# A change to a kernel

A Trainium2 kernel in Tile. Each change is traced through the code before it is run; then its result is given, and at the end why.

## The inputs

The reference program's inputs, by name, type and shape:

~~~text
x: float32 [4, 512, 512]
ctx_512: float32 [4, 512, 128]
L0_xattn_W_k: float32 [128, 128]
L0_xattn_b_k: float32 [128]
L0_xattn_ln_gamma: float32 [512]
L0_xattn_ln_beta: float32 [512]
L0_ffn_router_w: float32 [16, 512]
L0_ffn_e_bias: float32 [16]
L0_ffn_gate_up_proj: float32 [16, 384, 512]
L0_ffn_down_proj: float32 [16, 512, 192]
L0_ffn_shared_gate_w: float32 [192, 512]
L0_ffn_shared_up_w: float32 [192, 512]
L0_ffn_shared_down_w: float32 [512, 192]
L1_xattn_Wq: float32 [512, 512]
L1_xattn_Wkv_expand: float32 [1024, 128]
L1_xattn_Wout: float32 [512, 512]
L1_ffn_W1: float32 [2048, 512]
L1_ffn_W2: float32 [512, 2048]
~~~

## The kernel

This version passes the check below. Parts that the changes do not touch are left out, as marked.

~~~python
from contextlib import ExitStack, nullcontext
import itertools
import numpy as np
import concourse.bacc as bacc
import concourse.bass as bass
import concourse.tile as tile
from concourse import bass_utils, mybir
F32 = mybir.dt.float32
F16 = mybir.dt.float16
BF16 = mybir.dt.bfloat16
I32 = mybir.dt.int32
I16 = mybir.dt.int16
U32 = mybir.dt.uint32
AF = mybir.ActivationFunctionType
ALU = mybir.AluOpType
AX = mybir.AxisListType
PSUM = bass.MemoryType.PSUM
DRAM = bass.MemoryType.DRAM
P = 128
B = 4
S = 512
D = 512
C = 128
NT = 16
E = 16
TOPK = 4
I = 192
NBLK = 79
NMAIN = 72
PREP = 3
FILL = (4, 4)
LAG = 3
HOTV = 2
STEPS = NT + 10
STAGES = (("inv", 11), ("hot", 10), ("down", 9), ("h", 8), ("route", 8), ("up", 7), ("soft", 6), ("sim", 5), ("front", 0))
BANKS = {"f": ("f", 2), "s": ("f", 2), "tr": ("tr", 1), "h": ("d", 1), "u": ("u", 2), "d": ("d", 1)}
LOV = 1
LOM = 1
PRIO = {}
WSTB = 2
WS = 64.0
IWS = 1.0 / 64.0
class K:
    def __init__(self, tc, nc, a):
        self.tc, self.nc, self.a = tc, nc, a
    def split(self, hi, lo, src, scale=1.0):
        nc = self.nc
        if scale == 1.0:
            nc.scalar.copy(hi, src)
            nc.vector.tensor_tensor(lo, src, hi, ALU.subtract)
        else:
            nc.scalar.activation(hi, src, AF.Copy, scale=scale)
            nc.vector.scalar_tensor_tensor(lo, src, scale, hi, ALU.mult, ALU.subtract)
    def consts(self, pool, tmp):
        nc, a = self.nc, self.a
        self.idf = pool.tile([P, P], F32, name="idf")
        nc.sync.dma_start(self.idf, a["ident"])
        self.idh = pool.tile([P, P], F16, name="idh")
        nc.vector.tensor_copy(self.idh, self.idf)
        self.trib = pool.tile([P, P], BF16, name="trib")
        self.oneb = pool.tile([P, P], BF16, name="oneb")
        self.nhalf = pool.tile([P, 4], F32, name="nhalf")
        nc.vector.memset(self.oneb, 1.0)
        nc.vector.memset(self.nhalf, -0.5)
        self.onef = pool.tile([P, 32], F32, name="onef")
        nc.vector.memset(self.onef, 1.0)
        c = tmp.tile([P, 401], F32, name="con")
        nc.sync.dma_start(c, a["con"])
        nc.vector.tensor_copy(self.trib, c[:, 0:P])
        self.tric = pool.tile([E, E], F32, name="tric")
        nc.vector.tensor_tensor(self.tric, c[0:E, 0:E], self.idf[0:E, 0:E], ALU.add)
        self.iotah = pool.tile([P, 2 * P], F16, name="iotah")
        nc.vector.tensor_copy(self.iotah, c[:, P:3 * P])
        self.iota = pool.tile([P, E], F32, name="iota")
        nc.vector.tensor_copy(self.iota, c[:, P:P + E])
        self.tok = pool.tile([P, NT], F32, name="tok")
        nc.vector.tensor_copy(self.tok, c[:, 3 * P:3 * P + NT])
        self.iop = pool.tile([P, 1], F32, name="iop")
        nc.vector.tensor_copy(self.iop, c[:, 400:401])
        self.pad = pool.tile([P, 1], F32, name="pad")
        nc.vector.tensor_scalar(self.pad, self.iop, float(B * S + 1), None, ALU.add)
    def rsqrt(self, out, var, eps):
        n = var.shape[-1]
        self.nc.gpsimd.tensor_scalar(out, var, eps, None, ALU.add)
        self.nc.gpsimd.tensor_tensor(out, out, self.nhalf[:, 0:n], ALU.pow)
    def transpose4(self, psp, src, tag="tr", bufs=1):
        ps = psp.tile([P, 512], F32, name=tag, bufs=bufs)
        for k in range(4):
            self.nc.tensor.transpose(ps[:, k * P:(k + 1) * P], src[:, k * P:(k + 1) * P], self.idf)
        return ps
    def phase_a(self, wk, work, psp, prep, mid, front, w0_load, w1_load):
        nc, a = self.nc, self.a
        ld = nc.sync.dma_start
        self.T = {}
        self.fr, self.mid = front, mid
        self.load_x(0, work)
        w = self.wa = {}
        def weight(n, sh, src, pool=wk):
            w[n] = pool.tile(sh, F32, name=n)
            ld(w[n], src)
        weight("wk", [P, P], a["wkT"])
        weight("bk", [P, 1], a["bk"])
        self.load_x(1, work)
        self.load_x(2, work)
        weight("gam", [P, S], a["gamma"].broadcast_to([P, S]), mid)
        weight("bet", [P, S], a["beta"].broadcast_to([P, S]), mid)
        weight("eb", [P, E], a["ebias"].broadcast_to([P, E]))
        w["sgu"] = wk.tile([P, 4, 400], F32, name="sgu")
        w["sdw"] = wk.tile([P, 2, D], F32, name="sdw")
        zh = wk.tile([P, P], F16, name="zh")
        nc.gpsimd.memset(zh, 0.0)
        self.invp = psp.tile([P, 512], F32, name="inv", bufs=1)
        nc.tensor.matmul(self.invp[:, 0:2 * P], lhsT=zh, rhs=self.iotah, start=True, stop=False)
        self.cum = work.tile([P, 1, E], BF16, name="cum", bufs=3)
        nc.vector.memset(self.cum, 0.0)
        for j in range(STEPS):
            if j == 2:
                ld(w["sgu"], a["sgu"])
                ld(w["sdw"], a["sdn"])
            if j == 8:
                for d in self.acc:
                    ld(d[B * S:, :], a["zero"])
            for f, o in STAGES:
                if 0 <= j - o < NT:
                    self.prio(f, getattr(self, "a_" + f), j - o, work, psp)
            if j + 3 < NT:
                self.load_x(j + 3, work)
            for f in prep[PREP * j:PREP * (j + 1)]:
                self.prio("prep", f)
            if j == NT:
                w0_load()
            if j == NT + 6:
                w1_load()
        assert not any(k[0] in ("pq", "am") for k in self.T)
        for f in prep[PREP * STEPS:]:
            f()
    def prio(self, n, f, *args):
        d = PRIO.get(n, 0)
        self.tc.cur_priority -= d
        f(*args)
        self.tc.cur_priority += d
    def load_x(self, i, work):
        x = self.T["x", i] = self.fr.tile([P, D], F32, name="x", bufs=3)
        self.nc.sync.dma_start(x, self.a["x"][i // 4, i % 4 * P:(i % 4 + 1) * P, :])
        if i % 4 == 0:
            c = self.T["c", i // 4] = self.fr.tile([P, S], F32, name="cx", bufs=1)
            self.nc.sync.dma_start(c, self.a["ctxT"][i // 4])
    def bank(self, n):
        n, b = BANKS[n]
        return dict(name=n, bufs=b)
    def a_front(self, i, work, psp):
        nc, T, w = self.nc, self.T, self.wa
        mm = nc.tensor.matmul
        b, t = divmod(i, 4)
        x = T.pop(("x", i))
        mv = work.tile([P, 1, 2], F32, name="mva", bufs=4)
        self.stats(work, mv[:, 0, :], x, "a")
        rs, nb = self.norm_coef(work, mv, 1e-5, "a")
        if t == 0:
            ps = psp.tile([P, 512], F32, **self.bank("f"))
            mm(ps, lhsT=w["wk"], rhs=T.pop(("c", b)), start=True, stop=True)
            kT = T["kT", b] = self.mid.tile([P, S], F32, name="kT", bufs=2)
            nc.scalar.activation(kT, ps, AF.Identity, bias=w["bk"], scale=1.0)
            kv = T["kv", b] = self.fr.tile([P, 4, P], F32, name="kv", bufs=1)
            ps = self.transpose4(psp, kT, *self.bank("f").values())
            nc.scalar.copy(kv.rearrange("p k c -> p (k c)"), ps)
            T["pt", b] = self.fr.tile([P, 4, S], F32, name="pt", bufs=1)
        xn = self.fr.tile([P, D], F32, name="xn", bufs=2)
        nc.scalar.activation(xn, x, AF.Identity, bias=nb, scale=rs)
        ps = self.transpose4(psp, xn, *self.bank("f").values())
        pt = T["pt", b]
        nc.scalar.copy(pt[:, :, t * P:(t + 1) * P], ps.rearrange("p (k c) -> p k c", k=4))
        if t == 3:
            kv = T.pop(("kv", b))
            ps = psp.tile([P, 512], F32, **self.bank("f"))
            for k in range(4):
                mm(ps, lhsT=kv[:, k, :], rhs=pt[:, k, :], start=k == 0, stop=k == 3)
            oT = T["oT", b] = self.mid.tile([P, S], F32, name="oT", bufs=2)
            nc.scalar.copy(oT, ps)
    def a_sim(self, i, work, psp):
        nc, T = self.nc, self.T
        b, t = divmod(i, 4)
        sc = 512.0 ** -0.5
        xr = T["xr", i] = work.tile([P, D], F32, name="xr", bufs=3)
        nc.sync.dma_start(xr, self.a["x"][b, t * P:(t + 1) * P, :])
        ps = psp.tile([P, 512], F32, **self.bank("s"))
        nc.tensor.matmul(ps, lhsT=T["oT", b][:, t * P:(t + 1) * P], rhs=T["kT", b], start=True, stop=True)
        mv = work.tile([P, 1, 2], F32, name="mvb", bufs=4)
        self.stats(work, mv[:, 0, :], ps, "b")
        rs, nb = self.norm_coef(work, mv, 1e-6 / (sc * sc), "b")
        t1 = T["t1", i] = self.mid.tile([P, S], F32, name="t1", bufs=3)
        nc.scalar.activation(t1, ps, AF.Identity, bias=nb, scale=rs)
        nc.gpsimd.tensor_tensor(t1, t1, self.wa["gam"], ALU.mult)
    def a_soft(self, i, work, psp):
        nc, T = self.nc, self.T
        xr = T.pop(("xr", i))
        t1 = T.pop(("t1", i))
        mx = work.tile([P, 2], F32, name="mx", bufs=4)
        nc.vector.tensor_tensor_reduce(t1, t1, self.wa["bet"], -1.0, 3.0e38, ALU.add, ALU.min, accum_out=mx[:, 0:1])
        nc.scalar.activation(t1, t1, AF.Exp, bias=mx[:, 0:1], scale=-1.0, accum_out=mx[:, 1:2])
        ri = work.tile([P, 1], F32, name="ri", bufs=4)
        nc.vector.reciprocal(ri, mx[:, 1:2])
        nc.vector.scalar_tensor_tensor(xr, t1, ri, xr, ALU.mult, ALU.add)
        nc.sync.dma_start(self.acc[0][i * P:(i + 1) * P, :], xr)
        mv = work.tile([P, 1, 2], F32, name="mvc", bufs=4)
        self.stats(work, mv[:, 0, :], xr, "c")
        rs, nb = self.norm_coef(work, mv, 1e-5, "c")
        x1n = T["x1n", i] = work.tile([P, D], F32, name="x1n", bufs=3)
        nc.scalar.activation(x1n, xr, AF.Identity, bias=nb, scale=rs)
        nc.sync.dma_start(self.xnd[i * P:(i + 1) * P, 0:D], x1n)
    def a_up(self, i, work, psp):
        nc, T = self.nc, self.T
        ps = self.transpose4(psp, T.pop(("x1n", i)), *self.bank("tr").values())
        xt = work.tile([P, D], F32, name="xt", bufs=2)
        nc.scalar.copy(xt, ps)
        ps = psp.tile([P, 512], F32, **self.bank("u"))
        for k in range(4):
            nc.tensor.matmul(ps[:, 0:400], lhsT=xt[:, k * P:(k + 1) * P], rhs=self.wa["sgu"][:, k, :], start=k == 0, stop=k == 3)
        if i % 2 == 0:
            T["lg", i // 2] = work.tile([P, 2, E], F32, name="lg", bufs=2)
        nc.vector.tensor_scalar(T["lg", i // 2][:, i % 2, :], ps[:, 384:400], -1.0, 87.0, ALU.mult, ALU.min)
        th = work.tile([P, I], F32, name="th", bufs=1)
        nc.scalar.activation(th, ps[:, 0:I], AF.Tanh, scale=0.5)
        nc.vector.scalar_tensor_tensor(th, th, 1.0, ps[:, 0:I], ALU.add, ALU.mult)
        h = T["h", i] = work.tile([P, I], F32, name="h", bufs=2)
        nc.vector.scalar_tensor_tensor(h, ps[:, I:2 * I], 0.5, th, ALU.mult, ALU.mult)
    def a_h(self, i, work, psp):
        nc, T = self.nc, self.T
        h = T.pop(("h", i))
        ps = psp.tile([P, 2, P], F32, **self.bank("h"))
        nc.tensor.transpose(ps[:, 0, :], h[:, 0:P], self.idf)
        nc.tensor.transpose(ps[0:64, 1, :], h[:, P:I], self.idf)
        hs = T["hs", i] = work.tile([P, 2, P], F32, name="hs", bufs=2)
        nc.scalar.copy(hs[:, 0, :], ps[:, 0, :])
        nc.scalar.copy(hs[0:64, 1, :], ps[0:64, 1, :])
    def a_down(self, i, work, psp):
        nc, T = self.nc, self.T
        hs = T.pop(("hs", i))
        sdw = self.wa["sdw"]
        ps = psp.tile([P, 512], F32, **self.bank("d"))
        nc.tensor.matmul(ps, lhsT=hs[:, 0, :], rhs=sdw[:, 0, :], start=True, stop=False)
        nc.tensor.matmul(ps, lhsT=hs[0:64, 1, :], rhs=sdw[0:64, 1, :], start=False, stop=True)
        ys = work.tile([P, D], F32, name="ys", bufs=2)
        nc.scalar.copy(ys, ps)
        nc.sync.dma_start(self.acc[1][i * P:(i + 1) * P, :], ys)
    def a_route(self, i, work, psp):
        if i % 2:
            pj, qj = self.route(i - 1, self.T.pop(("lg", i // 2)), self.wa["eb"], work, psp)
            for t in range(2):
                self.T["pq", i - 1 + t] = [z[:, t * TOPK:(t + 1) * TOPK] for z in (pj, qj)]
            if i == NT - 1:
                for t in range(NT):
                    self.a_hot(t, work, psp)
                    self.a_inv(t, work, psp)
    def a_hot(self, i, work, psp):
        if ("pq", i) in self.T:
            pj, qj = self.T.pop(("pq", i))
            self.T["am", i] = self.hot(i, pj, work), qj
    def a_inv(self, i, work, psp):
        if ("am", i) in self.T:
            am, qj = self.T.pop(("am", i))
            self.invert(i, am, qj, work)
    def stats(self, work, mv, src, tag):
        st = work.tile([P, 6], F32, name="st" + tag, bufs=8)
        self.nc.vector.bn_stats(st, src)
        self.nc.vector.bn_aggr(mv, st)
    def norm_coef(self, work, mv, eps, tag):
        n = mv.shape[1]
        rs = work.tile([P, n], F32, name="rs" + tag, bufs=4)
        nb = work.tile([P, n], F32, name="nb" + tag, bufs=4)
        self.rsqrt(rs, mv[:, :, 1], eps)
        self.nc.vector.scalar_tensor_tensor(nb, mv[:, :, 0], -1.0, rs, ALU.mult, ALU.mult)
        return rs, nb
    def h_split(self, work, psp, h, hh, hl, tag, bufs):
        nc = self.nc
        ps = psp.tile([P, 512], F32, name=tag, bufs=bufs)
        nc.tensor.transpose(ps[:, 0:P], h[:, 0:P], self.idf)
        nc.tensor.transpose(ps[:, P:2 * P], h[:, P:2 * P], self.idf)
        self.split(hh.rearrange("p a c -> p (a c)"), hl.rearrange("p a c -> p (a c)"), ps[:, 0:2 * P])
    def gate(self, h, u, sil, scale):
        nc = self.nc
        nc.vector.scalar_tensor_tensor(h[:, 0:P], u[:, 0:P], scale, sil[:, 0:P], ALU.mult, ALU.mult)
        dup = lambda z: z[:, P:I].rearrange("p (o f) -> p o f", o=1).broadcast_to([P, 2, 64])
        nc.vector.scalar_tensor_tensor(h[:, P:2 * P].rearrange("p (o f) -> p o f", o=2), dup(u), scale, dup(sil), ALU.mult, ALU.mult)
    def down(self, ps, hh, hl, w0, w1, w2):
        mm = self.nc.tensor.matmul
        mm(ps, lhsT=hh[:, 0, :], rhs=w0, start=True, stop=False)
        mm(ps, lhsT=hl[:, 0, :], rhs=w0, start=False, stop=False)
        mm(ps, lhsT=hh[:, 0, :], rhs=w1, start=False, stop=False)
        mm(ps, lhsT=hh[:, 1, :], rhs=w2, start=False, stop=False)
        return mm(ps, lhsT=hl[0:64, 1, :], rhs=w2[0:64], start=False, stop=True)
    def prep_gu(self, st, e, i):
        h = self.guh[:, e].rearrange("p k c -> p (k c)")
        l = self.gul[:, e].rearrange("p k c -> p (k c)")
        s = slice(i * 512, (i + 1) * 512)
        f = st.tile([P, 512], F32, name="wst", bufs=WSTB)
        self.nc.sync.dma_start(f, self.a["gu"][e, :, s])
        self.split(h[:, s], l[:, s], f, WS)
    def prep_down(self, st, e):
        nc = self.nc
        w = st.tile([P, 3, D], F16, name="dst", bufs=2)
        f = st.tile([P, 2, D], F32, name="dwf", bufs=1)
        nc.sync.dma_start(f, self.a["dn"][e])
        if e % LOV:
            nc.scalar.activation(w[:, 0, :], f[:, 0, :], AF.Copy, scale=WS)
            nc.vector.scalar_tensor_tensor(w[:, 1, :], f[:, 0, :], WS, w[:, 0, :], ALU.mult, ALU.subtract)
        else:
            (nc.scalar.mul if LOM else nc.gpsimd.tensor_scalar_mul)(f[:, 0, :], f[:, 0, :], WS)
            nc.scalar.copy(w[:, 0, :], f[:, 0, :])
            nc.gpsimd.tensor_tensor(w[:, 1, :], f[:, 0, :], w[:, 0, :], ALU.subtract)
        nc.scalar.activation(w[:, 2, :], f[:, 1, :], AF.Copy, scale=WS)
        nc.vector.scalar_tensor_tensor(w[64:, 2, :], f[64:, 1, :], WS, w[64:, 2, :], ALU.mult, ALU.subtract)
        nc.sync.dma_start(self.dnd[:, :, e, :], w)
    def blocks(self, wk, work, psp):
        nc, a = self.nc, self.a
        iob = self.iop
        cumb = self.cum[:, 0, :]
        ps = psp.tile([P, 512], F32, name="sm", bufs=1)
        nc.tensor.matmul(ps[:, 0:E], lhsT=self.oneb, rhs=cumb, start=True, stop=True)
        nc.tensor.matmul(ps[0:E, E:E + 1], lhsT=cumb, rhs=self.oneb[:, 0:1], start=True, stop=True)
        bi = work.tile([P, E + 1], I32, name="bi")
        nc.vector.tensor_scalar(bi[:, 0:E], ps[:, 0:E], 63.5, 1.0 / 128.0, ALU.add, ALU.mult)
        nc.vector.tensor_scalar(bi[0:E, E:E + 1], ps[0:E, E:E + 1], 63.5, 1.0 / 128.0, ALU.add, ALU.mult)
        nbk = work.tile([P, E], F32, name="nbk")
        nc.vector.tensor_copy(nbk, bi[:, 0:E])
        n1 = work.tile([E, 1], F32, name="n1")
        nc.vector.tensor_copy(n1, bi[0:E, E:E + 1])
        tr = work.tile([E, E], BF16, name="tr16")
        nc.vector.tensor_scalar(tr, self.tric[0:E, 0:E], n1, None, ALU.mult)
        ps = psp.tile([P, 512], F32, name="sm", bufs=1)
        nc.tensor.matmul(ps[:, 0:E], lhsT=self.oneb[0:E, :], rhs=tr, start=True, stop=True)
        bend = work.tile([P, E], F32, name="bend")
        nc.vector.tensor_copy(bend, ps[:, 0:E])
        boff = work.tile([P, E], F32, name="boff")
        nc.vector.tensor_tensor(boff, bend, nbk, ALU.subtract)
        cmp = work.tile([P, E], F32, name="cmp")
        nc.vector.tensor_scalar(cmp, bend, iob, None, ALU.is_le)
        ebk = work.tile([P, 1], F32, name="ebk")
        nc.vector.tensor_reduce(ebk, cmp, AX.X, ALU.add)
        nc.vector.tensor_scalar(ebk, ebk, float(E - 1), None, ALU.min)
        ohb = work.tile([P, E], F32, name="ohb")
        nc.vector.tensor_scalar(ohb, self.iota, ebk, None, ALU.is_equal)
        q = work.tile([P, E], F32, name="q")
        v = work.tile([P, 2], F32, name="v")
# ... lines 345 to 347 left out
        dg = work.tile([P, 2, 80], BF16, name="dg", bufs=1)
        nc.vector.tensor_scalar(dg[:, 0, :], self.idf[:, 0:80], v[:, 1:2], None, ALU.mult)
        nc.vector.tensor_scalar(dg[:, 1, :], self.idf[:, 0:80], ebk, None, ALU.mult)
        inv = work.tile([P, 2 * P], F32, name="invs", bufs=1)
        nc.scalar.copy(inv, self.invp[:, 0:2 * P])
        ps = psp.tile([P, 512], F32, name="sm", bufs=1)
        nc.tensor.matmul(ps[:, 0:160], lhsT=self.oneb, rhs=dg.rearrange("p a c -> p (a c)"), start=True, stop=True)
        et = wk.tile([1, 80], I32, name="et")
        nc.vector.tensor_copy(et, ps[0:1, 80:160])
        self.ebc = wk.tile([P, 80], F32, name="ebc")
        nc.scalar.copy(self.ebc, ps[:, 80:160])
        sel = work.tile([P, 2, 80], F32, name="sel", bufs=1)
        for h in range(2):
            nc.vector.tensor_scalar(sel[:, h, :], ps[:, 0:80], -128.0 * h, self.iop, ALU.add, ALU.is_equal)
        ps = psp.tile([P, 512], F32, name="sm", bufs=1)
        for h in range(2):
            nc.tensor.matmul(ps[:, 0:80], lhsT=inv[:, h * P:(h + 1) * P], rhs=sel[:, h, :], start=h == 0, stop=h == 1)
        idx = wk.tile([P, 80], I32, name="idx")
        nc.vector.tensor_scalar(idx, ps[:, 0:80], -1.0, 0.0, ALU.add, ALU.max)
        t = work.tile([P, 80], F32, name="pd", bufs=1)
        nc.vector.tensor_scalar(t, ps[:, 0:80], 0.0, self.pad, ALU.is_equal, ALU.mult)
        dst = wk.tile([P, 80], I32, name="dst")
        nc.vector.scalar_tensor_tensor(dst, ps[:, 0:80], -1.0, t, ALU.add, ALU.add)
        self.et, self.idx, self.dst = et, idx, dst
        self.nblk = wk.tile([1, 1], I32, name="nblk")
        nc.vector.tensor_copy(self.nblk, bend[0:1, E - 1:E])
    def moe(self, gp, work, psp, lo, hi, fill=()):
        nc = self.nc
        st = {}
        def fetch(i):
            gx = gp.tile([P, D + E], F32, name="gx", bufs=4)
            nc.gpsimd.indirect_dma_start(
                out=gx, out_offset=None, in_=self.xnd,
                in_offset=bass.IndirectOffsetOnAxis(ap=self.idx[:, i:i + 1], axis=0),
                bounds_check=B * S - 1, oob_is_err=False)
            st["gx", i] = gx
        def turn(i):
            gx = st.pop(("gx", i))
            ps = self.transpose4(psp, gx, "tr", 2)
            du = work.tile([P, E], F32, name="du", bufs=2)
            wt = work.tile([P, 1], F32, name="wt", bufs=6)
            nc.vector.scalar_tensor_tensor(du, self.iota, self.ebc[:, i:i + 1], gx[:, D:D + E], ALU.is_equal, ALU.mult, accum_out=wt)
            st["wt", i] = wt
            xh = work.tile([P, D], F16, name="xh", bufs=3)
            xl = work.tile([P, D], F16, name="xl", bufs=3)
            self.split(xh, xl, ps)
            st["x", i] = xh, xl
        def up(i):
            xh, xl = st.pop(("x", i))
            with (self.tc.issue_after(st["mark", i - 2].ins) if i >= lo + 2 else nullcontext()):
                ev = nc.tensor.value_load(self.et[0:1, i:i + 1], min_val=0, max_val=E - 1)
            ps = psp.tile([P, 512], F32, name="gu", bufs=2)
# ... lines 400 to 406 left out
            sil = work.tile([P, I], F32, name="sil")
            nc.scalar.activation(sil, ps[:, 0:I], AF.Silu, scale=IWS)
            h = work.tile([P, 2 * P], F32, name="h")
            self.gate(h, ps[:, I:2 * I], sil, IWS)
            st["h", i] = h, ev
        def hturn(i):
            h, ev = st.pop(("h", i))
            hh = work.tile([P, 2, P], F16, name="hh")
            hl = work.tile([P, 2, P], F16, name="hl")
            self.h_split(work, psp, h, hh, hl, "ht", 1)
            st["hh", i] = hh, hl, ev
        def down(i):
            hh, hl, ev = st.pop(("hh", i))
            ps = psp.tile([P, 512], F32, name="y", bufs=2)
            w = [z[:, bass.ds(ev, 1), :].rearrange("p a c -> p (a c)") for z in self.dw]
            self.down(ps, hh, hl, w[0], w[1], w[2])
            y = work.tile([P, D], F32, name="ysb", bufs=3)
            wt = st.pop(("wt", i))
            if i % 2:
                nc.scalar.activation(y, ps, AF.Copy, scale=wt)
            else:
                nc.vector.tensor_scalar(y, ps, wt, None, ALU.mult)
            nc.gpsimd.indirect_dma_start(
                out=self.acc[i % 2], out_offset=bass.IndirectOffsetOnAxis(ap=self.dst[:, i:i + 1], axis=0),
                in_=y, in_offset=None, bounds_check=B * S + P - 1, oob_is_err=True, compute_op=ALU.add)
        for i in range(lo - 5, hi + 1):
            for f, o in ((fetch, 5), (turn, 2), (up, 1), (hturn, 0), (down, -1)):
                if lo <= i + o < hi:
                    f(i + o)
            if i % 4 == 0 and 0 <= i // 4 < len(fill):
                fill[i // 4]()
    def route(self, i, lg, eb, work, psp):
        nc = self.nc
        N = 2
        sg = work.tile([P, N, E], F32, name="sg", bufs=2)
        nc.scalar.activation(sg, lg, AF.Exp)
        nc.vector.tensor_scalar(sg, sg, 1.0, None, ALU.add)
        nc.vector.reciprocal(sg, sg)
        sb = work.tile([P, N, E], F32, name="sb", bufs=2)
        nc.vector.tensor_tensor(sb, sg, eb.rearrange("p (o e) -> p o e", o=1).broadcast_to([P, N, E]), ALU.add)
        ix = work.tile([P, N, 8], U32, name="ix", bufs=2)
        for t in range(N):
            m8 = work.tile([P, 8], F32, name="m8", bufs=4)
            nc.vector.max(m8, sb[:, t, :])
            nc.vector.max_index(ix[:, t, :], m8, sb[:, t, :])
        ef = work.tile([P, N, 4], F32, name="ef", bufs=2)
        nc.vector.tensor_copy(ef, ix[:, :, 0:4])
        oh = work.tile([P, 4 * N, E], BF16, name="oh", bufs=2)
        oh4 = oh.rearrange("p (t j) e -> p t j e", j=4)
        nc.vector.tensor_tensor(
            oh,
            ef.rearrange("p t (j o) -> p (t j) o", o=1).broadcast_to([P, 4 * N, E]),
            self.iota.rearrange("p (o e) -> p o e", o=1).broadcast_to([P, 4 * N, E]), ALU.is_equal)
        mk = work.tile([P, N, E], BF16, name="mk", bufs=2)
        with nc.allow_low_precision("0/1 counts are exact in bfloat16"):
            nc.vector.tensor_reduce(mk, oh.rearrange("p (t j) e -> p t e j", j=4), AX.X, ALU.add)
        ps = psp.tile([P, 512], F32, name="sm", bufs=1)
        ps = ps[:, 0:N * E].rearrange("p (t e) -> p t e", t=N)
        nc.tensor.matmul(ps, lhsT=self.trib, rhs=mk, start=True, stop=False)
        nc.tensor.matmul(ps, lhsT=self.oneb, rhs=self.cum.broadcast_to([P, N, E]), start=False, stop=False)
        nc.tensor.matmul(ps[:, 1, :], lhsT=self.oneb, rhs=mk[:, 0, :], start=False, stop=True)
        cum = work.tile([P, 1, E], BF16, name="cum", bufs=3)
        cu = work.tile([P, 1, E], BF16, name="cu", bufs=2)
# ... lines 470 to 472 left out
        tmp = work.tile([P, N, 4, E], F32, name="tmp", bufs=2)
        nc.vector.tensor_tensor(tmp, oh4, ps.rearrange("p t (o e) -> p t o e", o=1).broadcast_to([P, N, 4, E]), ALU.mult)
        rv = work.tile([P, 4 * N], F32, name="rv", bufs=2)
        nc.vector.tensor_reduce(rv, tmp, AX.X, ALU.add)
        ri = work.tile([P, 4 * N], I32, name="rki", bufs=2)
        nc.vector.tensor_scalar(ri, rv, -63.5, 1.0 / 128.0, ALU.add, ALU.mult)
        rh = work.tile([P, 4 * N], F32, name="rkh", bufs=2)
        nc.vector.tensor_copy(rh, ri)
        pj = work.tile([P, 4 * N], F32, name="pj", bufs=3)
        nc.vector.scalar_tensor_tensor(pj, rh, -128.0, rv, ALU.mult, ALU.add)
        qj = work.tile([P, 4 * N], F32, name="qj", bufs=3)
        nc.vector.scalar_tensor_tensor(qj, ef.rearrange("p t j -> p (t j)"), 16.0, rh, ALU.mult, ALU.add)
        gm = work.tile([P, N, E], F32, name="gm", bufs=2)
        nc.vector.tensor_tensor(gm, sg, mk, ALU.mult)
        cs = work.tile([P, N], F32, name="cs", bufs=2)
        nc.vector.tensor_reduce(cs, gm, AX.X, ALU.add)
        nc.vector.tensor_scalar(cs, cs, 1e-20, WS, ALU.add, ALU.mult)
        nc.vector.reciprocal(cs, cs)
        nc.vector.tensor_tensor(gm, gm, cs.rearrange("p (t o) -> p t o", o=1).broadcast_to([P, N, E]), ALU.mult)
        nc.sync.dma_start(self.xnd[i * P:(i + N) * P, D:D + E].rearrange("(t p) e -> p t e", p=P), gm)
        return pj, qj
    def hot(self, i, pj, work):
        am = []
        eng = self.nc.vector if i >= NT - HOTV else self.nc.gpsimd
        for j in range(TOPK):
            t = work.tile([P, P], F16, name="am", bufs=12)
            eng.tensor_scalar(t, self.iotah[:, 0:P], pj[:, j:j + 1], None, ALU.is_equal)
            am.append(t)
        return am
    def invert(self, i, am, qj, work):
        nc = self.nc
        for j in range(TOPK):
            bm = work.tile([P, 2 * P], F16, name="bm", bufs=4)
            nc.vector.tensor_scalar(bm, self.iotah, qj[:, j:j + 1], self.tok[:, i:i + 1], ALU.is_equal, ALU.mult)
            for h in range(2):
                nc.tensor.matmul(self.invp[:, h * P:(h + 1) * P], lhsT=bm[:, h * P:(h + 1) * P], rhs=am[j],
                                 start=False, stop=i == NT - 1 and j == TOPK - 1 and h == 1)
    def combine(self, b, work):
        nc = self.nc
        x = self.xs[b] = work.tile([P, 4, D], F32, name="x2", bufs=2)
        n = 4 if b else 1
        for t in range(0, 4, n):
            r = slice((b * 4 + t) * P, (b * 4 + t + n) * P)
            s0, s1 = [d[r, :].rearrange("(t p) d -> p t d", p=P) for d in self.acc]
            nc.sync.dma_start(x[:, t:t + n, :], s0)
            nc.gpsimd.dma_start(x[:, t:t + n, :], s1, accum_op=ALU.add)
    def ln_t(self, work, psp, x, hi, lo, tag, pst, bufs, n=4):
        nc = self.nc
        for i in range(0, 4, n):
            mv = work.tile([P, n, 2], F32, name="mv" + tag)
# ... lines 523 to 525 left out
            for t in range(n):
                xn = work.tile([P, D], F32, name="xn" + tag, bufs=1)
# ... lines 528 to 532 left out
    def ctx_in(self, b, work):
        cf = work.tile([P, S], F32, name="xnf", bufs=1)
        self.nc.sync.dma_start(cf, self.a["ctxT"][b])
        ch = work.tile([P, S], F16, name="ch", bufs=1)
        cl = work.tile([P, S], F16, name="cl", bufs=1)
        self.split(ch, cl, cf)
        return ch, cl
    def attn_kv(self, b, w, work, psp):
# ... lines 541 to 543 left out
        for g in range(4):
            gs = slice(g * P, (g + 1) * P)
            vs = slice(512 + g * P, 512 + (g + 1) * P)
            ps = psp.tile([P, 512], F32, name="ff", bufs=2)
# ... lines 548 to 550 left out
            kk = work.tile([P, 2, S], F16, name="kk", bufs=1)
# ... lines 552 to 554 left out
            ps = psp.tile([P, 4, P], F32, name="ff", bufs=2)
# ... lines 556 to 560 left out
            v = work.tile([P, 4, P], F32, name="vv", bufs=1)
# ... lines 562 to 564 left out
    def attn_in(self, b, work, psp):
        xh = work.tile([P, 4, S], F16, name="xh", bufs=1)
        xl = work.tile([P, 4, S], F16, name="xl", bufs=1)
        self.xq[b] = xh, xl
        return self.ln_t(work, psp, self.xs[b], xh, xl, "q", "tp", 2, 4 if b else 2)
    def attn_q(self, u, w, work, psp):
        nc = self.nc
# ... lines 572 to 575 left out
        kst = work.tile([97, 4, S], F16, name="kst", bufs=3)
        qst = work.tile([97, 4, S], F16, name="qst", bufs=3)
        v = work.tile([P, 4, P], F32, name="v", bufs=2)
# ... lines 579 to 582 left out
        ps = psp.tile([P, 512], F32, name="tp", bufs=2)
# ... lines 584 to 589 left out
        qq = work.tile([P, 2, S], F16, name="qq", bufs=2)
# ... lines 591 to 595 left out
    def max_half(self, u, h2, work, psp):
# ... lines 597 to 599 left out
        if h2 == 0:
            self.nm[u] = work.tile([P, 4, 4], F32, name="nm", bufs=3)
        nm = self.nm[u]
        def score(o, hh, qt):
            mm(o, lhsT=qst[0:96, hh, qt * P:(qt + 1) * P], rhs=kst[0:96, hh, 0:(qt + 1) * P], start=True, stop=True)
        def row(o, hh, qt):
            wd = (qt + 1) * P
            ms = work.tile([P, 512], BF16, name="ms", bufs=2)
            nc.vector.tensor_tensor_reduce(ms[:, 0:wd], o, self.cmask[:, 512 - wd:512], -1.0 / 64.0, 3.0e38, ALU.add, ALU.min, accum_out=nm[:, hh, qt:qt + 1])
        A, C = h2, h2 + 1
        for js in (((A, 3, 0),), ((A, 2, 128), (A, 0, 0)), ((C, 3, 0),), ((C, 2, 128), (C, 0, 0)), ((A, 1, 0), (C, 1, 256))):
            ps = psp.tile([P, 512], F32, name="s", bufs=3)
# ... lines 612 to 616 left out
    def max_row(self, u, work, psp):
        nc = self.nc
        qst = self.stk[u][1]
        m = work.tile([P, 16], F16, name="m", bufs=2)
        nc.vector.tensor_copy(m, self.nm.pop(u).rearrange("p a b -> p (a b)"))
        ps = psp.tile([P, P], F16, name="tp", bufs=2)
        nc.tensor.transpose(ps[0:16, :], m, self.idh)
        mt = work.tile([16, P], F16, name="mt", bufs=2)
        nc.scalar.copy(mt, ps[0:16, :])
        nc.sync.dma_start(qst[96:97, :, :].rearrange("o h (t c) -> o (h t) c", c=P), mt)
    def av_half(self, u, h2, work, psp):
# ... lines 628 to 634 left out
        pt = work.tile([P, 2560], F32, name="pt", bufs=2)
        def score(o, c0, hh, kt):
            wd = 512 - kt * P
            mm(o[:, c0 % 512:c0 % 512 + wd], lhsT=kst[:, hh, kt * P:(kt + 1) * P], rhs=qst[:, hh, kt * P:512], start=True, stop=True)
            self.loc[u][hh, kt] = pt[:, c0:c0 + wd]
        A, C = h2, h2 + 1
        sel = {1: (0, 2, 512), 2: (1024, 2, 128), 3: (1536, 2, 128), 4: (2048, 2, 256)}
        for i, js in enumerate((((0, A, 0),), ((0, C, 0),), ((128, A, 1), (0, A, 3)), ((128, C, 1), (0, C, 3)), ((0, A, 2), (256, C, 2)))):
            ps = psp.tile([P, 512], F32, name="s", bufs=3)
            for c0, hh, kt in js:
                score(ps, i * 512 + c0, hh, kt)
            nc.scalar.activation(pt[:, i * 512:(i + 1) * 512], ps, AF.Exp, scale=sc)
            if i in sel:
                c0, n, st = sel[i]
                ap = pt[:, c0:c0 + n * st].rearrange("p (n c) -> p n c", n=n)[:, :, 0:P]
                self.sel = nc.gpsimd.affine_select(out=ap, in_=ap, pattern=[[0, n], [1, P]], compare_op=ALU.is_ge, fill=0.0, base=0, channel_multiplier=-1).ins
            yield
    def av_end(self, u, work, psp):
# ... lines 653 to 657 left out
        if g == 0:
            self.ao[b] = [work.tile([P, 4, S], F16, name=n, bufs=1) for n in ("aoh", "aol")]
        ri = work.tile([P, 512], F32, name="ri", bufs=1)
        ps = psp.tile([P, 512], F32, name="tp", bufs=2)
        av = psp.tile([P, 512], F32, name="av", bufs=1)
        for o, w in ((ps, None), (av, v)):
            for kt in range(4):
                for hh in range(4):
                    hs = slice(hh * 32, (hh + 1) * 32)
                    mm(o[hs, kt * P:512], lhsT=self.onef if w is None else w[:, kt, hs], rhs=loc[hh, kt], start=kt == 0, stop=kt == 3)
        nc.vector.reciprocal(ri, ps)
        nc.vector.tensor_tensor(ri, av, ri, ALU.mult)
        self.split(self.ao[b][0][:, g, :], self.ao[b][1][:, g, :], ri)
        yield
    def attn_out(self, b, w, work, psp):
# ... lines 673 to 676 left out
        for t in range(4):
            ts = slice(t * P, (t + 1) * P)
            ps = psp.tile([P, 512], F32, name="tp", bufs=2)
# ... lines 680 to 686 left out
    def ffn(self, b, x, w, work, psp):
# ... lines 688 to 690 left out
        xh = work.tile([P, 4, S], F16, name="fxh", bufs=1)
        xl = work.tile([P, 4, S], F16, name="fxl", bufs=1)
        st = {}
        def hid(hf, c):
            hs = slice(hf * 256, hf * 256 + 256)
            qi = st["qi", hf, c] = work.tile([P, 4, 512], I16, name="qi", bufs=2)
            for fp in range(4):
                ps = psp.tile([P, 512], F32, name="ff", bufs=2)
                for i in range(2):
                    f = c * 8 + fp * 2 + i
                    o = ps[:, i * 256:(i + 1) * 256]
                    for k in range(4):
                        lw = w["w1"][:, k, f * P:(f + 1) * P]
                        mm(o, lhsT=lw, rhs=xh[:, k, hs], start=k == 0, stop=False)
                        mm(o, lhsT=lw, rhs=xl[:, k, hs], start=False, stop=k == 3 and not full)
                        if full:
                            mm(o, lhsT=w["w1l"][:, k, f * P:(f + 1) * P], rhs=xh[:, k, hs], start=False, stop=k == 3)
                nc.vector.tensor_scalar(qi[:, fp, :], ps, 10.0, None, ALU.mult)
                yield
        def act(hf, c):
            if c == 0:
                st[hf] = [work.tile([P, 16, 256], F16, name=n, bufs=1) for n in ("ath", "atl")]
            ga = work.tile([P, 4, 512], F32, name="ga", bufs=1)
            nc.scalar.activation(ga, st["qi", hf, c], AF.Gelu_apprx_tanh, scale=0.1)
            for fp in range(4):
                s = slice(c * 8 + fp * 2, c * 8 + fp * 2 + 2)
                hi, lo = [z[:, s, :].rearrange("p a c -> p (a c)") for z in st[hf]]
                nc.vector.tensor_copy(hi, ga[:, fp, :])
                nc.gpsimd.tensor_tensor(lo, ga[:, fp, :], hi, ALU.subtract)
        def outp(hf, t):
            ts = slice(t * P, (t + 1) * P)
            r = b * S + (hf * 2 + t) * P
            y = work.tile([P, D], F32, name="yo", bufs=1)
            nc.sync.dma_start(y, self.x3d[r:r + P, :])
            ps = psp.tile([P, 512], F32, name="ff", bufs=2)
            ath, atl = st[hf]
            for f in range(16):
                mm(ps, lhsT=ath[:, f, ts], rhs=w["w2"][:, f, :], start=f == 0, stop=False)
                mm(ps, lhsT=atl[:, f, ts], rhs=w["w2"][:, f, :], start=False, stop=f == 15 and not full)
                if full:
                    mm(ps, lhsT=ath[:, f, ts], rhs=w["w2l"][:, f, :], start=False, stop=f == 15)
# ... lines 732 to 749 left out
    def check_w(self, work, src, hi):
        nc = self.nc
        f = work.tile([P, 512], F32, name="wf", bufs=1)
        nc.sync.dma_start(f, src)
        du = work.tile([P, 512], BF16, name="ms", bufs=2)
        nc.vector.scalar_tensor_tensor(du, f, 1.0, hi, ALU.mult, ALU.not_equal, accum_out=self.neq[:, self.nneq:self.nneq + 1])
        self.nneq += 1
    def load_attn(self, wp, work):
        nc, a = self.nc, self.a
        w = self.w = {}
        for n, sh in (("kvh", [P, 1024]), ("kvl", [P, 1024]), ("qh", [P, 4, 512]), ("ql", [P, 4, 512]), ("oh", [P, 4, 512]), ("ol", [P, 4, 512])):
            w[n] = wp.tile(sh, F16, name="w_" + n)
        fl = lambda z: z.rearrange("p k n -> p (k n)")
        def step(src, hi, lo, s, scale):
            f = work.tile([P, 512], F32, name="wst", bufs=4)
            nc.sync.dma_start(f, src[:, s])
            self.split(hi[:, s], lo[:, s], f, scale)
# ... lines 767 to 771 left out
    def layer1(self, wp, work, psp):
        nc, a = self.nc, self.a
        w = self.w
        for n, sh in (("w1", [P, 4, 2048]), ("w2", [P, 16, 512])):
            w[n] = wp.tile(sh, F16, name="w_" + n)
        fl = lambda z: z.rearrange("p k n -> p (k n)")
        self.cmask = wp.tile([P, 512], F32, name="cmask")
        nc.sync.dma_start(self.cmask, a["cmask"])
        self.neq = wp.tile([P, 32], F32, name="neq")
        self.nneq = 0
        self.xs, self.xq, self.stk, self.nm, self.loc, self.ao = {}, {}, {}, {}, {}, {}
        N = 4 * B
        def run(g, n=None):
            for _ in g if n is None else zip(range(n), g):
                pass
        kv = itertools.chain(*[self.attn_kv(b, w, work, psp) for b in range(B)])
# ... lines 788 to 794 left out
        def filler():
            while True:
                if fill and next(fill[0], self) is self:
                    fill.pop(0)
                    continue
                yield
        ff = filler()
        for s in range(2 * N + 2):
# ... lines 803 to 805 left out
            if u < N:
                main.append(self.max_half(u, 2 * half, work, psp))
            late = self.av_half(u - 1, 2 * half, work, psp) if u else None
            if half == 0 and u + 1 < N:
                main.append(self.attn_q(u + 1, w, work, psp))
            if half == 1 and g == 2 and b + 1 < B:
                main.append(self.attn_in(b + 1, work, psp))
            if s < 8:
                main.append(kv)
            n = 0
            while main or late:
                if late and (n >= LAG or not main):
                    main.append(late)
                    late = None
                for m in list(main):
                    if m is kv and n >= 3 or next(m, self) is self:
                        main.remove(m)
                n += 1
                if n <= FILL[half]:
                    next(ff)
            if half:
                if u < N:
                    self.max_row(u, work, psp)
                if u:
                    run(self.av_end(u - 1, work, psp))
                    pb, pg = divmod(u - 1, 4)
                    if pg == 3:
                        run(self.attn_out(pb, w, work, psp))
                        fill.append(self.ffn(pb, self.xs[pb], w, work, psp))
            if half == 1 and 1 <= u < 5:
                with self.tc.issue_after(self.sel):
                    for n in ("w1", "w2"):
                        nc.gpsimd.dma_start(fl(w[n])[:, (u - 1) * 2048:u * 2048], a[n][:, (u - 1) * 2048:u * 2048])
            if half == 1 and u == 1:
                with self.tc.issue_after(self.sel):
                    self.combine(1, work)
            if half == 1 and g == 1 and u > 4 and b + 1 < B:
                self.combine(b + 1, work)
            if u >= 8:
# ... lines 845 to 849 left out
        nq = wp.tile([P, 1], F32, name="nq")
        nc.vector.tensor_reduce(nq, self.neq, AX.X, ALU.max)
        nqb = wp.tile([P, 1], BF16, name="nqb")
        nc.vector.tensor_scalar(nqb, nq, 0.0, None, ALU.is_gt)
        ps = psp.tile([P, 512], F32, name="ff", bufs=2)
        nc.tensor.matmul(ps[0:1, 0:1], lhsT=nqb, rhs=self.oneb[:, 0:1], start=True, stop=True)
        self.flag = wp.tile([1, 1], I32, name="flag")
        nc.vector.tensor_copy(self.flag, ps[0:1, 0:1])
        return w
    def exact_ffn(self, w, wp, work, psp):
        nc, a = self.nc, self.a
        for n, k in (("w1", 4), ("w2", 16)):
            w[n + "l"] = wp.tile(list(w[n].shape), F16, name="l_" + n)
            l = w[n + "l"].rearrange("p k n -> p (k n)")
            h = w[n].rearrange("p k n -> p (k n)")
            for i in range(0, 8192, 2048):
                f = work.tile([P, 2048], F32, name="ga", bufs=1)
                nc.sync.dma_start(f, a[n][:, i:i + 2048])
                nc.vector.tensor_tensor(l[:, i:i + 2048], f, h[:, i:i + 2048], ALU.subtract)
        for b in range(B):
            x = work.tile([P, 4, D], F32, name="x2", bufs=1)
# ... lines 871 to 873 left out
def build(tc, nc, a, out, dbg={}):
    k = K(tc, nc, a)
    with ExitStack() as top:
        pool = lambda st, name, bufs=1, **kw: st.enter_context(tc.tile_pool(name=name, bufs=bufs, **kw))
        cp = pool(top, "const")
        dr = pool(top, "dram", space=DRAM)
        with tc.tile_pool(name="tmp", bufs=1) as tmp:
            k.consts(cp, tmp)
        k.out = out
        k.acc = [dr.tile([B * S + P, D], F32, name=f"acc{i}") for i in range(2)]
        k.xnd = dr.tile([B * S, D + E], F32, name="xnd")
        k.x3d = dbg.get("x3") or dr.tile([B * S, D], F32, name="x3d")
        k.dnd = dr.tile([P, 3, E, D], F16, name="dnd")
        k.kd = dr.tile([4 * B, P, 2, S], F16, name="kd")
        k.qd = dr.tile([4 * B, P, 2, S], F16, name="qd")
        k.vd = dr.tile([4 * B, P, 4, P], F32, name="vd")
        with ExitStack() as moe:
            right = dict(side="right")
            gp = pool(moe, "gu", **right)
            k.guh = gp.tile([P, E, 4, 384], F16, name="guh")
            k.gul = gp.tile([P, E, 4, 384], F16, name="gul")
            k.dw = []
            def load_down(i, st):
                st.close()
                dp = pool(moe, f"dn{i}", **right)
                k.dw.append(dp.tile([P, E, D], F16, name=f"dw{i}"))
                for e in range(0, E, 4):
                    nc.sync.dma_start(k.dw[i][:, e:e + 4], k.dnd[:, i, e:e + 4])
            with ExitStack() as st:
                s1, s2 = ExitStack(), ExitStack()
                wk, work = pool(st, "wk"), pool(st, "wa", 2)
                stg = pool(st, "sa", 2)
                psp = pool(st, "pa", 2, space=PSUM)
                mid, front = pool(s1, "mi", 2), pool(s2, "fr", 2, **right)
                prep = [lambda e=e: k.prep_down(stg, e) for e in range(E)]
                gu = [lambda e=e, i=i: k.prep_gu(stg, e, i) for e in range(E) for i in range(3)]
                prep = [f for t in zip(prep, gu[0::3], gu[1::3]) for f in t] + gu[2::3]
                k.phase_a(wk, work, psp, prep, mid, front, lambda: load_down(0, s2), lambda: load_down(1, s1))
                k.blocks(cp, work, psp)
            wq = pool(top, "wq")
            load_down(2, ExitStack())
            with ExitStack() as st:
                work = pool(st, "wm", 2)
                psp = pool(st, "pm", 2, space=PSUM)
                k.moe(work, work, psp, 0, NMAIN, k.load_attn(wq, work))
                v = nc.values_load(k.nblk[0:1, 0:1], min_val=0, max_val=NBLK)
                with tc.If(v > NMAIN):
                    k.moe(work, work, psp, NMAIN, NBLK)
        with ExitStack() as st:
            wp = pool(st, "wp")
            with ExitStack() as s2:
                work = pool(s2, "wl", 2)
                psp = pool(s2, "pl", 2, space=PSUM)
                w = k.layer1(wp, work, psp)
            v = nc.values_load(k.flag[0:1, 0:1], min_val=0, max_val=P)
            with tc.If(v > 0):
                with ExitStack() as s2:
                    wl, work = pool(s2, "wx"), pool(s2, "wf", 1)
                    psp = pool(s2, "pf", 2, space=PSUM)
                    k.exact_ffn(w, wl, work, psp)
def layout(x, ctx_512, L0_xattn_W_k, L0_xattn_b_k, L0_xattn_ln_gamma, L0_xattn_ln_beta, L0_ffn_router_w, L0_ffn_e_bias, L0_ffn_gate_up_proj, L0_ffn_down_proj, L0_ffn_shared_gate_w, L0_ffn_shared_up_w, L0_ffn_shared_down_w, L1_xattn_Wq, L1_xattn_Wkv_expand, L1_xattn_Wout, L1_ffn_W1, L1_ffn_W2):
    c = np.ascontiguousarray
    def kc(w):
        return c(w.reshape(-1, P, w.shape[1]).transpose(1, 0, 2))
    def dn(w):
        t = w.T
        return np.stack([t[:P], np.concatenate([t[P:], t[P:]], 0)], 1)
# ... lines 941 to 943 left out
    return {
# ... lines 945 to 947 left out
        "bk": c(L0_xattn_b_k.reshape(C, 1)),
        "gamma": c(L0_xattn_ln_gamma.reshape(1, S)),
        "beta": c(L0_xattn_ln_beta.reshape(1, S)),
        "ebias": c(L0_ffn_e_bias.reshape(1, E)),
        "sgu": kc(np.concatenate([L0_ffn_shared_gate_w.T, L0_ffn_shared_up_w.T, L0_ffn_router_w.T], 1)),
        "gu": c(L0_ffn_gate_up_proj.transpose(0, 2, 1).reshape(E, 4, P, 2 * I).transpose(0, 2, 1, 3).reshape(E, P, 8 * I)),
        "dn": c(np.stack([dn(w) for w in L0_ffn_down_proj], 0)),
        "sdn": c(dn(L0_ffn_shared_down_w)),
        "wkv": c(L1_xattn_Wkv_expand.T),
        "wq": kc(L1_xattn_Wq.T).reshape(P, -1),
# ... lines 958 to 961 left out
        "con": np.concatenate([
            np.triu(np.ones((P, P), f), 1), np.tile(np.arange(2 * P, dtype=f), (P, 1)),
            np.arange(1, B * S + 1, dtype=f).reshape(NT, P).T, np.arange(P, dtype=f).reshape(P, 1)], 1),
        "cmask": m,
        "zero": np.zeros((P, D), np.float32),
        "k64": np.full((1, 4 * S), 64.0, np.float16),
    }
def kernel(**inputs):
    arrays = layout(**{n: np.asarray(v) for n, v in inputs.items()})
    nc = bacc.Bacc("TRN2", target_bir_lowering=False, num_devices=1)
    a = {n: nc.dram_tensor("in_" + n, v.shape, mybir.dt.from_np(v.dtype), kind="ExternalInput").ap() for n, v in arrays.items()}
    out = nc.dram_tensor("out_0_dram", [B * S, D], F32, kind="ExternalOutput").ap()
    with tile.TileContext(nc, schedule_with_timeline_sim=True) as tc:
        build(tc, nc, a, out)
    r = bass_utils.run_bass_kernel_spmd(nc, [{"in_" + n: v for n, v in arrays.items()}], core_ids=[0])
    return np.asarray(r.results[0]["out_0_dram"]).reshape(B, S, D)
~~~

## The check

Each version is built for the chip and then run in the instruction-level simulator with its race detector on. The run must end, and the outputs must be finite and agree with the reference within bounds. A version can fail by a data race, a semaphore race, a deadlock, NaN or inf, wrong values, a read of memory that it has not written, or a refusal by the build. The simulator fills memory that was never written with NaN and refuses most reads of bytes that still belong to an earlier tile. Tile gives a tile its slot at its first write; tiles of one tag take their slots in the order in which the code first writes them, while other ready work may be reordered; a deadlock over slots is found when the kernel is built. The race detector takes semaphore waits and drains, with what follows from them, as order. Queue order serves between TensorE's matmuls and transposes, except in the row-tile case below; on another engine it does not order a compute instruction's write after an earlier compute instruction's read, whatever the distance. It also counts as data races, when nothing orders them, two engines on one PSUM bank and 32-partition quadrant, reads included; two matmuls from different row tiles of one tiling mode into one bank and quadrant; and two Pool instructions in which different Q7 cores both read or both write the same 16 partitions, the cores being counted from each operand's start partition. A wait on an engine's compute instruction covers its earlier compute instructions. Most reads of SBUF or PSUM bytes last written under another tensor's name are refused, padding included.

## Change 1, to the kernel above

~~~diff
--- before.py
+++ after.py
@@ -35,6 +35,15 @@
 STAGES = (("inv", 11), ("hot", 10), ("down", 9), ("h", 8), ("route", 8), ("up", 7), ("soft", 6), ("sim", 5), ("front", 0))
 BANKS = {"f": ("f", 2), "s": ("f", 2), "tr": ("tr", 1), "h": ("d", 1), "u": ("u", 2), "d": ("d", 1)}
 LOV = 1
+GJ = 2
+SJ = 4
+XE = 0
+XB = 3
+XD = 3
+XRB = 3
+X1B = 3
+PA = 1
+PREP0 = 0
 LOM = 1
 PRIO = {}
 WSTB = 2
@@ -64,6 +73,8 @@
         nc.vector.memset(self.nhalf, -0.5)
         self.onef = pool.tile([P, 32], F32, name="onef")
         nc.vector.memset(self.onef, 1.0)
+        warm = tmp.tile([P, 1], F32, name="warm")
+        nc.scalar.activation(warm, self.onef[:, 0:1], AF.Exp)
         c = tmp.tile([P, 401], F32, name="con")
         nc.sync.dma_start(c, a["con"])
         nc.vector.tensor_copy(self.trib, c[:, 0:P])
@@ -96,15 +107,12 @@
         self.load_x(0, work)
         w = self.wa = {}
         def weight(n, sh, src, pool=wk):
-            w[n] = pool.tile(sh, F32, name=n)
+            w[n] = pool.tile(sh, F32, name=n, bufs=1)
             ld(w[n], src)
         weight("wk", [P, P], a["wkT"])
         weight("bk", [P, 1], a["bk"])
-        self.load_x(1, work)
-        self.load_x(2, work)
-        weight("gam", [P, S], a["gamma"].broadcast_to([P, S]), mid)
-        weight("bet", [P, S], a["beta"].broadcast_to([P, S]), mid)
-        weight("eb", [P, E], a["ebias"].broadcast_to([P, E]))
+        for i in range(1, XD):
+            self.load_x(i, work)
         w["sgu"] = wk.tile([P, 4, 400], F32, name="sgu")
         w["sdw"] = wk.tile([P, 2, D], F32, name="sdw")
         zh = wk.tile([P, P], F16, name="zh")
@@ -114,25 +122,34 @@
         self.cum = work.tile([P, 1, E], BF16, name="cum", bufs=3)
         nc.vector.memset(self.cum, 0.0)
         for j in range(STEPS):
-            if j == 2:
+            if XE and j + XD < NT:
+                self.load_x(j + XD, work)
+            if j == GJ:
+              with self.tc.issue_after(self.lx.ins):
+                weight("gam", [P, S], a["gamma"].broadcast_to([P, S]), mid)
+                weight("bet", [P, S], a["beta"].broadcast_to([P, S]), mid)
+            if j == SJ:
+              with self.tc.issue_after(self.lx.ins):
                 ld(w["sgu"], a["sgu"])
                 ld(w["sdw"], a["sdn"])
+                weight("eb", [P, E], a["ebias"].broadcast_to([P, E]))
             if j == 8:
+              with self.tc.issue_after(self.lx.ins):
                 for d in self.acc:
                     ld(d[B * S:, :], a["zero"])
             for f, o in STAGES:
                 if 0 <= j - o < NT:
                     self.prio(f, getattr(self, "a_" + f), j - o, work, psp)
-            if j + 3 < NT:
-                self.load_x(j + 3, work)
-            for f in prep[PREP * j:PREP * (j + 1)]:
+            if not XE and j + XD < NT:
+                self.load_x(j + XD, work)
+            for f in prep[max(PREP * (j - PREP0), 0):max(PREP * (j - PREP0 + 1), 0)]:
                 self.prio("prep", f)
             if j == NT:
                 w0_load()
             if j == NT + 6:
                 w1_load()
         assert not any(k[0] in ("pq", "am") for k in self.T)
-        for f in prep[PREP * STEPS:]:
+        for f in prep[PREP * (STEPS - PREP0):]:
             f()
     def prio(self, n, f, *args):
         d = PRIO.get(n, 0)
@@ -140,8 +157,8 @@
         f(*args)
         self.tc.cur_priority += d
     def load_x(self, i, work):
-        x = self.T["x", i] = self.fr.tile([P, D], F32, name="x", bufs=3)
-        self.nc.sync.dma_start(x, self.a["x"][i // 4, i % 4 * P:(i % 4 + 1) * P, :])
+        x = self.T["x", i] = self.fr.tile([P, D], F32, name="x", bufs=XB)
+        self.lx = self.nc.sync.dma_start(x, self.a["x"][i // 4, i % 4 * P:(i % 4 + 1) * P, :])
         if i % 4 == 0:
             c = self.T["c", i // 4] = self.fr.tile([P, S], F32, name="cx", bufs=1)
             self.nc.sync.dma_start(c, self.a["ctxT"][i // 4])
@@ -181,8 +198,9 @@
         nc, T = self.nc, self.T
         b, t = divmod(i, 4)
         sc = 512.0 ** -0.5
-        xr = T["xr", i] = work.tile([P, D], F32, name="xr", bufs=3)
-        nc.sync.dma_start(xr, self.a["x"][b, t * P:(t + 1) * P, :])
+        xr = T["xr", i] = work.tile([P, D], F32, name="xr", bufs=XRB)
+        with self.tc.issue_after(self.lx.ins):
+            nc.sync.dma_start(xr, self.a["x"][b, t * P:(t + 1) * P, :])
         ps = psp.tile([P, 512], F32, **self.bank("s"))
         nc.tensor.matmul(ps, lhsT=T["oT", b][:, t * P:(t + 1) * P], rhs=T["kT", b], start=True, stop=True)
         mv = work.tile([P, 1, 2], F32, name="mvb", bufs=4)
@@ -205,7 +223,7 @@
         mv = work.tile([P, 1, 2], F32, name="mvc", bufs=4)
         self.stats(work, mv[:, 0, :], xr, "c")
         rs, nb = self.norm_coef(work, mv, 1e-5, "c")
-        x1n = T["x1n", i] = work.tile([P, D], F32, name="x1n", bufs=3)
+        x1n = T["x1n", i] = work.tile([P, D], F32, name="x1n", bufs=X1B)
         nc.scalar.activation(x1n, xr, AF.Identity, bias=nb, scale=rs)
         nc.sync.dma_start(self.xnd[i * P:(i + 1) * P, 0:D], x1n)
     def a_up(self, i, work, psp):
@@ -294,13 +312,15 @@
         l = self.gul[:, e].rearrange("p k c -> p (k c)")
         s = slice(i * 512, (i + 1) * 512)
         f = st.tile([P, 512], F32, name="wst", bufs=WSTB)
-        self.nc.sync.dma_start(f, self.a["gu"][e, :, s])
+        with (self.tc.issue_after(self.lx.ins) if PA else nullcontext()):
+            self.nc.sync.dma_start(f, self.a["gu"][e, :, s])
         self.split(h[:, s], l[:, s], f, WS)
     def prep_down(self, st, e):
         nc = self.nc
         w = st.tile([P, 3, D], F16, name="dst", bufs=2)
         f = st.tile([P, 2, D], F32, name="dwf", bufs=1)
-        nc.sync.dma_start(f, self.a["dn"][e])
+        with (self.tc.issue_after(self.lx.ins) if PA else nullcontext()):
+            nc.sync.dma_start(f, self.a["dn"][e])
         if e % LOV:
             nc.scalar.activation(w[:, 0, :], f[:, 0, :], AF.Copy, scale=WS)
             nc.vector.scalar_tensor_tensor(w[:, 1, :], f[:, 0, :], WS, w[:, 0, :], ALU.mult, ALU.subtract)
~~~

### Trace

1. The hunks in order.
 - New constants GJ=2, SJ=4, XE=0, XB=XD=XRB=X1B=3, PA=1, PREP0=0.
 - `consts`: a [P, 1] tile `warm` in pool tmp, written by a ScalarE Exp of `self.onef[:, 0:1]`.
 - `weight`: `bufs=1` on tags wk, bk, gam, bet, eb.
 - The x preload becomes `range(1, XD)`; the loads of gam, bet and eb leave the preamble.
 - Step loop: gam and bet load at j=2; sgu, sdw and eb at j=4; the zero rows at j=8. All sit inside `issue_after(self.lx.ins)`. The x loads and prep slices are rewritten with the constants.
 - `load_x`: `bufs=XB`, and the DMA is kept in `self.lx`.
 - `a_sim`: `bufs=XRB`, and the xr DMA sits in `issue_after`.
 - `a_soft`: `bufs=X1B`.
 - `prep_gu` and `prep_down`: the staging DMA sits in `issue_after`, since PA=1.

2. `warm`. Who writes the operand? `nc.vector.memset(self.onef, 1.0)` is traced on the line before, over all 32 columns, so the Exp reads written bytes under the name onef. Tile makes the VectorE to ScalarE edge. The operands are SBUF, fp32, [P, 1] in and out. The result is e, finite, and nobody reads it. The tag is new, so it takes its own slot beside `con` in tmp. Later users of tmp's bytes are ordered by Tile's tracking. The Trainium skill says a load must precede an activation whose function set is not active, and that the compiler back end places it; an additional Exp alters no later function's result. Closed.

3. `weight(..., bufs=1)`. Is any of these tags written twice? Each of wk, bk, gam, bet and eb gets one `pool.tile` and one `ld`, so one slot serves. In pool wk, the default is already 1. In mid (default 2), gam and bet go from two slots of 2048 bytes to one each, so mid shrinks by 4096 bytes. `s1` still closes the same pool at the same place. Space does not grow; `warm` is small and dies with tmp.

4. Moved weight loads against their first readers.
 - gam is read in `a_sim`, whose first trip is at j=5 (`("sim", 5)`); it is written at j=2.
 - bet is read in `a_soft`, first at j=6; it is written at j=2.
 - sgu is read in `a_up`, first at j=7; it is written at j=4, before the stage loop of that step.
 - sdw is read in `a_down`, first at j=9.
 - eb is read as `self.wa["eb"]` in `a_route` for odd i, first i=1 at j=9; it is written at j=4, and the dict key exists by then.

 Every write is traced ahead of its reader, so Tile's read-after-write dependency puts a semaphore between the SP DMA and the reader. Names and shapes are unchanged. No stale read arises.

5. x loads. With XD=3 the preamble loads x0, x1, x2. With XE=0 the first branch never runs, and the later one loads x(j+3) after step j's stages: x3 at j=0, x8 at j=5, x15 at j=12, none from j=13. That is each tile once. x(j+3) takes the slot of x(j) among three, and x(j) has its last reader in `a_front(j)`, traced in the same step just before. cx has one slot: c1 loads with x4 at j=1, after the matmul of `a_front(0)` read c0. So loads and releases run forward in program order.

6. Is `self.lx` set before every use? `self.load_x(0, work)` runs at the top of `phase_a`, ahead of the loop and of every prep call. `dma_start` must give an object with `.ins`. `self.sel = nc.gpsimd.affine_select(...).ins` shows instruction calls returning such an object, and the wrapped DMA is created by the same kind of builder call. When `w0_load` closes front at j=16, lx is still the instruction of x15; only an ordering edge refers to it, not its tile. No attribute is missing on the printed lines.

7. Can `issue_after` close a cycle? Each edge says that an SP DMA is queued behind lx. Take j=5: `a_sim(0)` traces the xr0 DMA while lx is x7's load, traced at the end of j=4. x7 needs the slot of x4, hence `a_front(4)`, traced at j=4. That needs banks of tag f; earlier tiles of f come from fronts 0 to 3 only, because `a_sim(0)` asks for its f bank later. So x7 waits for nothing of sim 0. A middle trip, j=10: xr5 follows x12, which needs front(9), which needs f banks used up to sim(4) at j=9; sim(4) needs xr4 only in its soft stage, and xr4 itself follows x11. The chain only descends. Last: xr15 at j=20 follows x15, traced at j=12.

8. The same question for prep. At j=0 prep runs after `load_x(3)`, so `dwf`, `wst` and `dst` traffic queues behind x3, which needs front(0). Does front(0) need any prep result? It reads wk, bk, c0 and x0 only. At j=2, gam follows x4, needing front(1), which reads no gam. At j=4, sgu follows x6, needing front(3); front reads none of sgu, sdw or eb. At j=8, the zero rows follow x10, needing front(7). Within front(7), f banks go back to sim(2) at j=7, which reads gam, already behind x4. Each edge points from a later traced instruction to an earlier one, and slots of one tag go out in written order. Where a slot's earlier holder has its last access traced before the next tile's first write, as step 5 finds for x and cx, program order therefore satisfies every edge and every slot, which excludes a deadlock.

9. Does queue position get used in place of data order? The edge is NoSync. The Trainium skill says that two DMAs on one queue are not ordered in completion. Nothing here relies on that: gam, sgu, eb, xr, wst and dwf each get their own semaphore order from Tile by tile access, and the DRAM zero rows `d[B * S:, :]` precede the scatter users in the trace. The added blocks remove no wait.

10. Prep slices. With PREP0=0 the slice is `prep[3*j:3*j+3]`, equal to the old one. There are 16·3 + 16 = 64 entries; j=0..15 covers every prep_down with gu parts 0 and 1, and j=16..21 covers part 2. The tail slice starts at 78 and is empty. `w0_load` at j=16 reads dnd after the last prep_down at j=15. xr and x1n keep three slots, so rotation is as it was.

11. Weighing. No bytes lose a writer, no shape or value changes, no PSUM bank moves, and space falls. Left-out lines of blocks, route and moe do not touch the moved loads in what is printed. The riskiest new access is the xr DMA queued behind a slot-waiting x load; it closes on front(j) being traced before `load_x(j + XD)` and needing no later xr. The forecast is a pass, with residual risk in the new schedule.

Verdict before the run: it passes the check (chance of passing: 90 in 100).

### Result

The version passed the check.

## Why change 1 passed

A near version produced NaN or inf:

~~~text
NonfiniteError: dnd_96 has 65536 nan elements, 25%
~~~

From that version to this one (the hunks that bear on the fault; 7 others are left out):

~~~diff
--- before.py
+++ after.py
@@ -39,5 +39,10 @@
 SJ = 4
 XE = 0
-PREP0 = 2
+XB = 3
+XD = 3
+XRB = 3
+X1B = 3
+PA = 1
+PREP0 = 0
 LOM = 1
 PRIO = {}
~~~

The place most easily broken is the staging of `dnd`. `prep_down` writes one expert of it, and `load_down(0, ...)`, called by `if j == NT: w0_load()`, reads it back in chunks of four experts. Tile orders accesses as traced, so every `prep_down` must be traced before that call.

The prep list interleaves triples, so `prep_down(e)` sits at index 3e and e=15 at index 45. With `PREP0 = 0` the slice `prep[45:48]` runs at j=15, one step before the load at j=16.

The near version has `PREP0 = 2`. Its slice at j=16 is `prep[42:45]`, ending with e=14 written; e=15 follows at j=17, after the load was traced. The chunk e=12..15 then holds one unwritten expert. The message fits exactly: 128 · 512 = 65536 NaN elements, 25% of 128 · 4 · 512 = 262144. The message does not name the expert; the count and the code give it.

The deciding rule comes from the code's order of trace, with the check's rule that unwritten memory is NaN. The `issue_after` edges and the moved weight loads point only to earlier traced DMAs, and each load precedes its first reader. The other differing lines of the printed hunk do not alter this prep order; the seven hunks left out are not shown.

The trace in hindsight. Step 10 decided it: "`w0_load` at j=16 reads dnd after the last prep_down at j=15". Its recount holds: 48 interleaved entries, 16 more, 64 in all, j=16..21 for the last part, tail from 78. Step 8 is loose twice. The `dst` store to `dnd` sits outside the `issue_after` block and follows x3 only through the data of `dwf`, and front(0) also reads `self.idf` and `self.nhalf`, which `consts` writes before any prep. Step 11 named the xr DMA as the riskiest access, while the near run shows the `dnd` staging order as the one a neighbouring constant breaks. The result settles the doubts of steps 6 to 8: `.ins` exists and the queue edges closed no cycle. It settles nothing about the chip. No step rested on left-out lines.

To carry over. When a change shifts or re-slices a list of staged writes, find the index of the last write and the step it lands in, and compare that with the step at which the reload is traced.
